# A change to a kernel

A Trainium2 kernel in raw Bass. Each change is traced through the code before it is run; then its result is given, and at the end why.

## The inputs

From the reference program:

~~~python
kernel_name = 'mk_sandwich_d1_jaxref_r4_3aec03'
~~~

The reference program's inputs, by name, type and shape:

~~~text
L0_attn_x: float32 [8, 512, 512]
L0_attn_W_DKV: float32 [512, 128]
L0_attn_b_DKV: float32 [128]
L0_attn_W_DQ: float32 [512, 128]
L0_attn_b_DQ: float32 [128]
L0_attn_W_UK: float32 [128, 512]
L0_attn_b_UK: float32 [512]
L0_attn_W_UV: float32 [128, 512]
L0_attn_b_UV: float32 [512]
L0_attn_W_UQ: float32 [128, 512]
L0_attn_b_UQ: float32 [512]
L0_attn_W_KR: float32 [512, 32]
L0_attn_b_KR: float32 [32]
L0_attn_W_QR: float32 [512, 32]
L0_attn_b_QR: float32 [32]
L0_attn_W_O: float32 [512, 512]
L0_attn_b_O: float32 [512]
L0_ffn_router_weight: float32 [16, 512]
L0_ffn_e_bias: float32 [16]
L0_ffn_w_up: float32 [16, 512, 256]
L0_ffn_w_down: float32 [16, 256, 512]
L0_ffn_shared_up: float32 [512, 1024]
L0_ffn_shared_down: float32 [1024, 512]
~~~

## The kernel

This version passes the check below.

~~~python
from contextlib import ExitStack
import concourse.bass as bass
from concourse import mybir
F32 = mybir.dt.float32
F32R = mybir.dt.float32r
I32 = mybir.dt.int32
ALU = mybir.AluOpType
ACT = mybir.ActivationFunctionType
AX = mybir.AxisListType
P = 128
D = 512
B = 8
S = 512
T = B * S
NT = T // P
H = 16
HD = 32
LAT = 128
E = 16
FI = 256
SI = 1024
NTILE = (2 * T - E) // P + E
NROW = NTILE * P
EPS = 1e-5
SCALE = 1.0 / (HD ** 0.5)
class Plan:
    ENGINES = ("tensor", "vector", "scalar", "gpsimd", "sync")
    def __init__(self, new_sem):
        self.new_sem = new_sem
        self.queue = {e: [] for e in self.ENGINES}
        self.sem = {e: new_sem("s_" + e) for e in self.ENGINES}
        self.count = {e: 0 for e in self.ENGINES}
        self.dma_sem = {}
        self.dma_count = {}
        self.at = {}
    def op(self, engine, fn, waits=(), done=None):
        self.queue[engine].append((fn, tuple(waits), done is not None and (self.sem[engine], 1)))
        if done is not None:
            self.count[engine] += 1
            self.at[done] = (self.sem[engine], self.count[engine])
    def dma(self, engine, sem, copies, waits=(), done=None):
        if sem not in self.dma_sem:
            self.dma_sem[sem] = self.new_sem("d_" + sem)
            self.dma_count[sem] = 0
        for n, fn in enumerate(copies):
            self.queue[engine].append((fn, tuple(waits) if n == 0 else (), (self.dma_sem[sem], 16)))
            self.dma_count[sem] += 16
        if done is not None:
            self.at[done] = (self.dma_sem[sem], self.dma_count[sem])
    def last(self, name):
        out = []
        for e in ("tensor", "vector", "scalar", "gpsimd"):
            if self.count[e]:
                self.at[f"{name} {e}"] = (self.sem[e], self.count[e])
                out.append(f"{name} {e}")
        for s, c in self.dma_count.items():
            self.at[f"{name} {s}"] = (self.dma_sem[s], c)
            out.append(f"{name} {s}")
        return out
    def run(self, engine, eng):
        reached = {}
        for fn, waits, inc in self.queue[engine]:
            for w in waits:
                if w is None:
                    continue
                sem, value = self.at[w]
                if reached.get(sem.name, 0) < value:
                    eng.wait_ge(sem, value)
                    reached[sem.name] = value
            ins = fn(eng)
            if inc:
                ins.then_inc(*inc)
class Ring:
    def __init__(self, n):
        self.n, self.k, self.held = n, 0, [None] * n
    def next(self, reader):
        i = self.k % self.n
        self.k += 1
        before, self.held[i] = self.held[i], reader
        return i, before
class Carve:
    def __init__(self, room):
        self.room, self.at = room, 0
    def __call__(self, shape, dtype=F32):
        size = 1
        for d in shape[1:]:
            size *= d
        a = self.room[0:shape[0], self.at:self.at + size]
        self.at += size
        if dtype != F32:
            a = a.bitcast(dtype)
        if len(shape) == 3:
            a = a.rearrange("p (a b) -> p a b", b=shape[2])
        if len(shape) == 4:
            a = a.rearrange("p (a b c) -> p a b c", b=shape[2], c=shape[3])
        return a
def placer(nc, stack, tag):
    n = [0]
    def place(shape, dtype=F32):
        n[0] += 1
        return stack.enter_context(nc.sbuf_tensor(f"{tag}{n[0]}", shape, dtype))[:]
    return place
def variance(pl, tag, mv, w, waits):
    pl.op("vector", lambda e: e.tensor_scalar(w[:, 0, :], mv[:, :, 1], EPS, None, ALU.add), waits, f"{tag} ve")
def root(pl, tag, w):
    pl.op("scalar", lambda e: e.activation(w[:, 1, :], w[:, 0, :], ACT.Sqrt), [f"{tag} ve"], f"{tag} sq")
def inverse_root(pl, tag, w):
    ve, s0, r0, t, r = (w[:, i, :] for i in range(5))
    pl.op("vector", lambda e: e.reciprocal(r0, s0), [f"{tag} sq"], f"{tag} r0")
    pl.op("vector", lambda e: e.tensor_tensor(t, r0, r0, ALU.mult), [f"{tag} r0"], f"{tag} t1")
    pl.op("vector", lambda e: e.tensor_tensor(t, t, ve, ALU.mult), [f"{tag} t1"], f"{tag} t2")
    pl.op("vector", lambda e: e.tensor_scalar(t, t, -0.5, 1.5, ALU.mult, ALU.add), [f"{tag} t2"], f"{tag} t3")
    pl.op("vector", lambda e: e.tensor_tensor(r, r0, t, ALU.mult), [f"{tag} t3"], f"{tag} rstd")
def offset(pl, tag, mv, w):
    pl.op("vector", lambda e: e.scalar_tensor_tensor(out=w[:, 3, :], in0=mv[:, :, 0], scalar=-1.0, in1=w[:, 4, :],
                                                     op0=ALU.mult, op1=ALU.mult), [f"{tag} rstd"], f"{tag} off")
def nested(pl, waits, engines):
    for n in engines:
        pl.queue[n].append((lambda e: e.nop(), tuple(waits), False))
def loader(pl):
    def raw(a):
        return a.bitcast(F32) if a.dtype == F32R else a
    def load(eng, sem, pairs, done, waits=()):
        pl.dma(eng, sem, [lambda e, o=o, i=i: e.dma_start(raw(o), raw(i)) for o, i in pairs], waits, done)
    return load
def program(nc, ins, out):
    x_d = ins["L0_attn_x"].rearrange("b (t p) d -> b p t d", p=P)
    out_d = out.rearrange("b s d -> (b s) d")
    dram = lambda n, shape: nc.dram_tensor(n, shape, F32).ap()
    x1_d, h_d, sh_d = (dram(n, [T, D]) for n in ("x1_scratch", "h_scratch", "sh_scratch"))
    yp_d = dram("yp_scratch", [NROW, D])
    id_d = dram("id_scratch", [NTILE, P])
    hT_d = dram("hT_scratch", [B, P, 4, S])
    kq_d = dram("kq_scratch", [3, P, 4, S])
    with ExitStack() as ctx:
        pl = Plan(lambda name: ctx.enter_context(nc.semaphore(name)))
        sb = lambda n, s: ctx.enter_context(nc.sbuf_tensor(n, s, F32))
        ident = sb("ident", [P, P])
        lg = sb("lg", [P, NT, E])
        banks = [ctx.enter_context(nc.psum_tensor(f"bank{i}", [P, S], F32)) for i in range(8)]
        pl.dma("sync", "ident", [lambda e: e.dma_start(ident[:], ins["c_ident"])], done="ident")
        with ExitStack() as st:
            tail = attention(pl, ins, placer(nc, st, "a"), banks, ident, lg, x_d, x1_d, h_d, hT_d, kq_d)
        with ExitStack() as st:
            parts = feed_forward(pl, ins, placer(nc, st, "f"), banks, ident, lg, tail, out_d, h_d, hT_d, sh_d, id_d, yp_d)
        with ExitStack() as st:
            combine(pl, placer(nc, st, "c"), x1_d, yp_d, out_d, *parts)
        nested(pl, pl.last("end"), ["sync"])
        block = ctx.enter_context(nc.Block())
        @block.tensor
        def _(e):
            pl.run("tensor", e)
        @block.vector
        def _(e):
            pl.run("vector", e)
        @block.scalar
        def _(e):
            pl.run("scalar", e)
        @block.gpsimd
        def _(e):
            pl.run("gpsimd", e)
        @block.sync
        def _(e):
            pl.run("sync", e)
def attention(pl, ins, tile, banks, ident, lg, x_d, x1_d, h_d, hT_d, kq_d):
    NG = 4
    NU = B * NG
    NP = 8
    RS = 3
    xt = tile([P, 4, D])
    xnT = tile([P, 4, S])
    v = tile([P, 2, 4, D])
    KR = tile([P, 2, 4, S], F32R)
    pt = tile([P, NP, S])
    QR = tile([P, 2, 2, S], F32R)
    Kc = tile([P, RS, 4, S], F32R)
    Qc = tile([P, RS, 4, S], F32R)
    kq = tile([P, 4, S], F32R)
    acc = tile([P, 4, S])
    wdkv = tile([P, 4, LAT])
    wdq = tile([P, 4, LAT])
    wr = tile([P, 4, 2 * HD])
    wuk = tile([P, D])
    wuq = tile([P, D])
    wuv = tile([P, D])
    wo = tile([P, 4, D])
    rwT = tile([P, 4, E])
    pe = tile([2 * HD, S])
    bdkv = tile([P, 1])
    bdq = tile([P, 1])
    br = tile([2 * HD, 1])
    buk = tile([P, NG])
    buq = tile([P, NG])
    buv = tile([P, NG])
    bo = tile([P, D])
    ones = tile([P, HD])
    stats = tile([P, 4, 6])
    mv = tile([P, 4, 2])
    rw = tile([P, 5, 4])
    nstats = tile([P, 2, 4, 6])
    nmv = tile([P, 2, 4, 2])
    nrw = tile([P, 2, 5, 4])
    ckv = tile([P, S])
    cq = tile([P, S])
    krq = tile([2 * HD, S])
    krx = tile([P, 2, S], F32R)
    mx = tile([P, 4, 4])
    ctxT = tile([P, NG, S])
    yb = tile([P, 4, D])
    xb = tile([P, 4, D])
    hs = tile([P, 4, S])
    SC, MX, MS, CT = banks[0:2], banks[2:5], banks[5:7], banks[7]
    ms, mxr, scr, ptr = Ring(2), Ring(3), Ring(2), Ring(NP)
    load = loader(pl)
    col = lambda name: ins[name].rearrange("(p o) -> p o", o=1)
    w4 = lambda n: ins[n].rearrange("(k p) n -> p k n", p=P)
    for i in range(4):
        load("sync", f"x{i}", [(xt[:, i, :], x_d[0, :, i, :])], f"x 0 {i}")
    load("scalar", "w1", [
        (wdkv[:], w4("L0_attn_W_DKV")), (wdq[:], w4("L0_attn_W_DQ")),
        (wr[:, :, 0:HD], w4("L0_attn_W_KR")), (wr[:, :, HD:], w4("L0_attn_W_QR")),
        (bdkv[:], col("L0_attn_b_DKV")), (bdq[:], col("L0_attn_b_DQ")),
        (br[0:HD, :], col("L0_attn_b_KR")), (br[HD:, :], col("L0_attn_b_QR")),
        (pe[0:HD, :], ins["c_pe"]), (pe[HD:, :], ins["c_pe"])], "w1")
    load("sync", "w2", [
        (wuk[:], ins["L0_attn_W_UK"]), (wuq[:], ins["L0_attn_W_UQ"]), (wuv[:], ins["L0_attn_W_UV"]),
        (buk[:], ins["L0_attn_b_UK"]), (buq[:], ins["L0_attn_b_UQ"]),
        (buv[:], ins["L0_attn_b_UV"]), (xb[0:4, :, :], ins["c_sel"])], "w2")
    load("sync", "w3", [(bo[:], ins["L0_attn_b_O"].partition_broadcast(P)),
                        (wo[:], w4("L0_attn_W_O")), (rwT[:], w4("c_rwT"))], "w3")
    pl.op("gpsimd", lambda e: e.memset(ones[:], 1.0), done="ones")
    for z in range(2):
        pl.op("vector", lambda e, z=z: e.tensor_copy(KR[64:68, z, :, :], xb[0:4, :, :]), ["w2"], f"KR sel {z}")
    def front_load(b):
        if b < B:
            load("sync", "x", [(xt[:], x_d[b])], f"x {b}", [f"xT {b - 1}"])
    def front_norm(b):
        t = f"n{b}"
        def stat(half):
            for i in (2 * half, 2 * half + 1):
                pl.op("vector", lambda e, i=i: e.bn_stats(stats[:, i, :], xt[:, i, :]), [f"x {b} {i}" if b == 0 else f"x {b}"],
                      f"{t} st{i}")
            for i in (2 * half, 2 * half + 1):
                pl.op("vector", lambda e, i=i: e.bn_aggr(mv[:, i, :], stats[:, i, :]), [f"{t} st{i}"], f"{t} mv{i}")
            if half:
                variance(pl, t, mv, rw, [f"{t} mv{i}" for i in range(4)])
        def apply(half):
            if half == 0:
                inverse_root(pl, t, rw)
                offset(pl, t, mv, rw)
            for i in (2 * half, 2 * half + 1):
                pl.op("scalar", lambda e, i=i: e.activation(xt[:, i, :], xt[:, i, :], ACT.Identity, bias=rw[:, 3, i:i + 1],
                                                            scale=rw[:, 4, i:i + 1]), [f"{t} off"], f"xn {b} {i}")
        return [lambda: stat(0), lambda: stat(1), lambda: root(pl, t, rw), lambda: apply(0), lambda: apply(1)]
    def front_transpose(b, k):
        ev = f"xnT {b} {k}"
        m, free = ms.next(ev)
        for i in range(4):
            pl.op("tensor", lambda e, i=i: e.transpose(MS[m][:, i * P:(i + 1) * P], xt[:, i, k * P:(k + 1) * P], ident[:]),
                  [free, f"xn {b} {i}", "ident"], f"xTp {b} {k}" if i == 3 else None)
        if k == 3:
            pl.at[f"xT {b}"] = pl.at[f"xTp {b} 3"]
        pl.op("scalar", lambda e: e.copy(xnT[:, k, :], MS[m][:]), [f"xTp {b} {k}", b and f"r {b - 1}" or None], ev)
    def front_proj(b, what):
        w, bias, dst = {"kv": (wdkv, bdkv, ckv), "q": (wdq, bdq, cq), "r": (wr, br, krq)}[what]
        n = 2 * HD if what == "r" else LAT
        ev = f"c{what} {b}"
        m, free = ms.next(ev)
        for k in range(4):
            pl.op("tensor", lambda e, k=k: e.matmul(MS[m][0:n, :], w[:, k, :], xnT[:, k, :], start=k == 0, stop=k == 3),
                  [free, f"xnT {b} {k}", "w1"], f"{what} {b}" if k == 3 else None)
        if what != "r":
            old = [f"U {NG * b - 1} mm", f"v {b - 1} mm"] if b else []
            pl.op("scalar", lambda e: e.activation(dst[:], MS[m][:], ACT.Identity, bias=bias[:]), [f"{what} {b}"] + old, ev)
            return
        pl.op("vector", lambda e: e.scalar_tensor_tensor(out=krq[:], in0=MS[m][0:n, :], scalar=bias[:], in1=pe[:],
                                                         op0=ALU.add, op1=ALU.mult),
              [f"r {b}", "w1", b and f"krl {b - 1}" or None], ev)
        z = b % 2
        used = [f"stack {NG * (b - 2) + 3}", f"KR {b - 2}"] if b >= 2 else []
        pl.op("vector", lambda e: e.tensor_copy(krx[0:64, z, :], krq[:]), [ev] + used, f"krh {b}")
        pl.op("vector", lambda e: e.tensor_tensor(krx[64:128, z, :], krq[:], krx[0:64, z, :], ALU.subtract),
              [f"krh {b}"], f"krl {b}")
        rep = lambda r, k: krx[r:r + HD, z, :].unsqueeze(1).broadcast_to([HD, k, S])
        load("sync", f"KR{z}", [(KR[0:HD, z, :, :], rep(0, 4)), (KR[HD:2 * HD, z, :, :], rep(64, 4)),
                                (QR[0:HD, z, :, :], rep(96, 2)), (QR[HD:2 * HD, z, :, :], rep(32, 2))], f"KR {b}",
             [f"krl {b}"] + ([f"sc {NG * (b - 2) + 3} 3 3"] if b >= 2 else []))
    def front_v(b, i):
        ev = f"v {b} {i}"
        m, free = ms.next(ev)
        mm = f"v {b} mm" if i == 3 else f"vm {b} {i}"
        pl.op("tensor", lambda e: e.matmul(MS[m][:], ckv[:, i * P:(i + 1) * P], wuv[:], start=True, stop=True),
              [free, f"ckv {b}", "w2"], mm)
        pl.op("scalar", lambda e: e.copy(v[:, b % 2, i, :], MS[m][:]),
              [mm] + ([f"pv {NG * (b - 2) + 3} 3"] if b >= 2 else []), ev)
    def stack(u):
        b, g, z = u // NG, u % NG, u % RS
        y = b % 2
        def half(n, what, w, c, bias):
            ev = f"{what}lo {u}"
            mm = f"U {u} mm" if what == "q" else f"Uk {u}"
            m, free = ms.next(ev)
            pl.op("tensor", lambda e: e.matmul(MS[m][:], w[:, g * P:(g + 1) * P], c[:], start=True, stop=True),
                  [free, f"ckv {b}", f"cq {b}", "w2"], mm)
            hi, lo = kq[:, 2 * n, :], kq[:, 2 * n + 1, :]
            pl.op("scalar", lambda e: e.activation(hi, MS[m][:], ACT.Identity, bias=bias[:, g:g + 1]),
                  [mm, u and f"kq {u - 1}" or None], f"{what}hi {u}")
            pl.op("vector", lambda e: e.scalar_tensor_tensor(
                out=lo, in0=MS[m][:], scalar=bias[:, g:g + 1], in1=hi, op0=ALU.add, op1=ALU.subtract),
                [f"{what}hi {u}"], ev)
        def send():
            free = [f"sc {u - RS} 3 3"] if u >= RS else []
            load("sync", f"kq{z}", [(kq_d[z], kq[:])], f"kq {u}", [f"klo {u}", f"qlo {u}", u >= RS and f"stack {u - RS}" or None])
            rep = lambda r: krx[r:r + HD, y, :].unsqueeze(1).broadcast_to([HD, 4, S])
            load("sync", f"st{z}", [(Kc[96:128, z, :, :], rep(0)), (Qc[96:128, z, :, :], rep(32))], f"rope {u}",
                 [f"krl {b}"] + free)
            part = lambda n: kq_d[z, :, n, :].rearrange("(j p) s -> p j s", j=4)
            load("sync", f"st{z}", [(t[HD * k:HD * k + HD, z, :, :], part(n)) for t, k, n in (
                (Kc, 0, 0), (Kc, 1, 0), (Kc, 2, 1), (Qc, 0, 2), (Qc, 1, 3), (Qc, 2, 2))], f"stack {u}", [f"kq {u}"] + free)
        return [lambda: half(0, "k", wuk, ckv, buk), lambda: half(1, "q", wuq, cq, buq), send]
    def top(u, j, i):
        z = u % RS
        m, free = mxr.next(f"mx {u} {j} {i}")
        pl.op("tensor", lambda e: e.matmul(MX[m][:], Qc[:, z, j, i * P:(i + 1) * P], Kc[:, z, j, :], start=True, stop=True),
              [free, f"stack {u}"], f"mxm {u} {j} {i}")
        pl.op("vector", lambda e: e.tensor_reduce(mx[:, i, j:j + 1], MX[m][:], AX.X, ALU.max),
              [f"mxm {u} {j} {i}", u and f"mtp {u - 1}" or None], f"mx {u} {j} {i}")
    def top_rows(u):
        b = u // NG
        m, free = ms.next(f"m {u}")
        for i in range(4):
            pl.op("tensor", lambda e, i=i: e.transpose(MS[m][0:4, i * P:(i + 1) * P], mx[:, i, :], ident[:]),
                  [free, f"mx {u} 3 3"], f"mtp {u}" if i == 3 else None)
        pl.op("scalar", lambda e: e.mul(QR[64:68, b % 2, u % 2, :], MS[m][0:4, :], -1.0),
              [f"mtp {u}", u >= 2 and f"sc {u - 2} 3 3" or None], f"m {u}")
    held = {}
    def scores(u, i, j):
        b, z = u // NG, u % RS
        m, free = scr.next(f"ex {u} {i} {j}")
        last = f"sc {u} {i} {j}"
        pl.op("tensor", lambda e: e.matmul(SC[m][:], Kc[:, z, j, i * P:(i + 1) * P], Qc[:, z, j, :], start=True, stop=False),
              [free, f"stack {u}"])
        pl.op("tensor", lambda e: e.matmul(SC[m][:], KR[0:68, b % 2, j, i * P:(i + 1) * P], QR[0:68, b % 2, u % 2, :],
                                           start=False, stop=True), [f"m {u}", f"KR {b}", "KR sel 1"], last)
        p, used = ptr.next((f"pv {u} {i}", f"ac {u} {max(i, 1)} {j}"))
        held[u, i, j] = p
        pl.op("scalar", lambda e: e.activation(pt[:, p, :], SC[m][:], ACT.Exp, scale=SCALE), [last, *(used or ())],
              f"ex {u} {i} {j}")
        if i:
            a = pt[:, held[u, 0, j], :] if i == 1 else acc[:, j, :]
            pl.op("gpsimd", lambda e: e.tensor_tensor(acc[:, j, :], a, pt[:, p, :], ALU.add),
                  [f"ex {u} {i} {j}", f"ac {u} {i - 1} {j}" if i > 1 else (u and (f"cx {u - 1}" if j == 3 else f"den {u - 1}") or None)],
                  f"ac {u} {i} {j}")
    def values(u, i):
        b, g = u // NG, u % NG
        for j in range(4):
            h = 4 * g + j
            p = held[u, i, j]
            pl.op("tensor", lambda e, p=p, j=j, h=h: e.matmul(CT[HD * j:HD * j + HD, :], v[:, b % 2, i, h * HD:h * HD + HD],
                                                              pt[:, p, :], start=i == 0, stop=i == 3),
                  [f"ex {u} {i} {j}", f"v {b} {i}", u and f"ctxc {u - 1}" or None], f"pv {u} {i}" if j == 3 else None)
    rden = acc[:, 3, :]
    def normalise(u):
        b, g = u // NG, u % NG
        def total():
            m, free = ms.next(f"rd {u}")
            for j in range(4):
                pl.op("tensor", lambda e, j=j: e.matmul(MS[m][HD * j:HD * j + HD, :], ones[:], acc[:, j, :], start=True, stop=True),
                      [free, f"ac {u} 3 {j}", "ones"], f"den {u}" if j == 3 else None)
            pl.op("scalar", lambda e: e.copy(rden, MS[m][:]), [f"den {u}"], f"rd {u}")
        def part(n):
            cut = slice(n * P, (n + 1) * P)
            pl.op("vector", lambda e: e.reciprocal(rden[:, cut], rden[:, cut]), [f"rd {u}"], f"rden {u} {n}")
            pl.op("vector", lambda e: e.tensor_tensor(ctxT[:, g, cut], ctxT[:, g, cut], rden[:, cut], ALU.mult),
                  [f"ctxc {u}", f"rden {u} {n}"], f"cx {u}" if n == 3 else f"cxp {u} {n}")
        return [total] + [lambda n=n: part(n) for n in range(4)]
    def keep(u):
        b, g = u // NG, u % NG
        pl.op("scalar", lambda e: e.copy(ctxT[:, g, :], CT[:]), [f"pv {u} 3", b and f"o {b - 1}" or None], f"ctxc {u}")
    def project(b, i):
        ev = f"y {b} {i}"
        m, free = ms.next(ev)
        mm = f"o {b}" if i == 3 else f"om {b} {i}"
        for g in range(NG):
            pl.op("tensor", lambda e, g=g: e.matmul(MS[m][:], ctxT[:, g, i * P:(i + 1) * P], wo[:, g, :],
                                                    start=g == 0, stop=g == 3),
                  [free, f"cx {NG * b + 3}", "w3"], mm if g == 3 else None)
        pl.op("vector", lambda e: e.tensor_tensor(yb[:, i, :], MS[m][:], bo[:], ALU.add),
              [mm, "bias"] + ([f"h2s {b - 1}", f"hTp {b - 1} 3"] if b else []), ev)
    x1v = x1_d.rearrange("(b t p) d -> b p t d", p=P, t=4)
    hv = h_d.rearrange("(b t p) d -> b p t d", p=P, t=4)
    def again(b):
        old = [f"x1s {b - 1}", f"h {b - 1} 3"] if b else ["KR sel 1"]
        load("sync", "x2", [(xb[:], x_d[b])], f"x2 {b}", old)
    def norm(b, part):
        def stat(half):
            tt = f"l{b} {part}"
            for i in (2 * half, 2 * half + 1):
                pl.op("vector", lambda e, i=i: e.bn_stats(nstats[:, part, i, :], (xb if part else yb)[:, i, :]),
                      [f"x1 {b} {i}" if part else f"y {b} {i}"], f"{tt} st{i}")
            for i in (2 * half, 2 * half + 1):
                pl.op("vector", lambda e, i=i: e.bn_aggr(nmv[:, part, i, :], nstats[:, part, i, :]), [f"{tt} st{i}"], f"{tt} mv{i}")
            if half:
                variance(pl, tt, nmv[:, part], nrw[:, part], [f"{tt} mv{i}" for i in range(4)])
        def apply(half):
            tt = f"l{b} {part}"
            if half == 0:
                inverse_root(pl, tt, nrw[:, part])
                offset(pl, tt, nmv[:, part], nrw[:, part])
            for i in (2 * half, 2 * half + 1):
                r, o = nrw[:, part, 4, i:i + 1], nrw[:, part, 3, i:i + 1]
                src = (xb if part else yb)[:, i, :]
                pl.op("scalar", lambda e, i=i, r=r, o=o, src=src: e.activation(yb[:, i, :], src, ACT.Identity, bias=o, scale=r),
                      [f"{tt} off", f"x1 {b} {i}" if part else f"l{b} 0 mv{i}"], f"h {b} {i}" if part else f"yn {b} {i}")
                if part == 0:
                    pl.op("gpsimd", lambda e, i=i: e.tensor_tensor(xb[:, i, :], yb[:, i, :], xb[:, i, :], ALU.add),
                          [f"yn {b} {i}", f"x2 {b}"], f"x1 {b} {i}")
            if half and part == 0:
                load("sync", "x1s", [(x1v[b], xb[:])], f"x1s {b}", [f"x1 {b} 3"])
            if half and part:
                load("sync", "h2s", [(hv[b], yb[:])], f"h2s {b}", [f"h {b} 3"])
        return [lambda: stat(0), lambda: stat(1), lambda: root(pl, f"l{b} {part}", nrw[:, part]), lambda: apply(0), lambda: apply(1)]
    def turn(b, k):
        ev = f"hT {b} {k}"
        m, free = ms.next(ev)
        for i in range(4):
            pl.op("tensor", lambda e, i=i: e.transpose(MS[m][:, i * P:(i + 1) * P], yb[:, i, k * P:(k + 1) * P], ident[:]),
                  [free, f"h {b} {i}"], f"hTp {b} {k}" if i == 3 else None)
        pl.op("scalar", lambda e: e.copy(hs[:, k, :], MS[m][:]),
              [f"hTp {b} {k}"] + ([f"lgm {b - 1}", f"hTs {b - 1}"] if b else []), ev)
        if k == 3:
            load("sync", "hTs", [(hT_d[b], hs[:])], f"hTs {b}", [ev])
    def route(b):
        m, free = ms.next(f"lg {b}")
        for i in range(4):
            for k in range(4):
                pl.op("tensor", lambda e, i=i, k=k: e.matmul(MS[m][:, i * E:(i + 1) * E], hs[:, k, i * P:(i + 1) * P],
                                                             rwT[:, k, :], start=k == 0, stop=k == 3),
                      [free, f"hT {b} {k}", "w3"], f"lgm {b}" if i == 3 and k == 3 else None)
        pl.op("vector", lambda e: e.tensor_copy(lg[:, 4 * b:4 * b + 4, :], MS[m][:, 0:4 * E].rearrange("p (t e) -> p t e", e=E)),
              [f"lgm {b}"], f"lg {b}")
    def after(b):
        return ([lambda i=i: project(b, i) for i in range(4)], norm(b, 0), norm(b, 1),
                [lambda k=k: turn(b, k) for k in range(4)] + [lambda: route(b)])
    def before(b):
        return ([lambda k=k: front_transpose(b, k) for k in range(4)],
                [lambda w=w: front_proj(b, w) for w in ("kv", "q", "r")], [lambda i=i: front_v(b, i) for i in range(4)])
    def mixed(a, b):
        out = []
        for i in range(max(len(a), len(b))):
            out += a[i:i + 1] + b[i:i + 1]
        return out
    for f in front_norm(0):
        f()
    m, free = ms.next("bias")
    for g in range(NG):
        pl.op("tensor", lambda e, g=g: e.matmul(MS[m][:], buv[:, g:g + 1].broadcast_to([P, P]), wo[:, g, :], start=g == 0, stop=g == 3),
              ["w2", "w3"], "bias mm" if g == 3 else None)
    pl.op("vector", lambda e: e.tensor_tensor(bo[:], bo[:], MS[m][:], ALU.add), ["bias mm"], "bias")
    for k in range(4):
        front_transpose(0, k)
    for w in ("kv", "q", "r"):
        front_proj(0, w)
    for f in stack(0) + stack(1):
        f()
    front_load(1)
    for i in range(4):
        front_v(0, i)
    for j in range(4):
        for i in range(4):
            top(0, j, i)
    top_rows(0)
    for f in front_norm(1):
        f()
    for u in range(NU):
        b, g = u // NG, u % NG
        if g == 0 and b:
            again(b - 1)
        if g == 2:
            front_load(b + 2)
        mine = after(b - 1)[g] if b else []
        if g < 3:
            other = before(b + 1)[g] if b + 1 < B else []
        else:
            other = front_norm(b + 2) if b + 2 < B else []
        fill = mixed(normalise(u - 1) if u else [], (stack(u + 2) if u + 2 < NU else []) + other[0:1]) + mixed(mine, other[1:])
        tops = [(j, i) for j in range(4) for i in range(4)] if u + 1 < NU else []
        nt = nf = 0
        for step in range(16):
            i, j = divmod(step, 4)
            scores(u, i, j)
            while nt < len(tops) and nt < (step + 1) * 5 // 4:
                top(u + 1, *tops[nt])
                nt += 1
            if j == 3 and i:
                values(u, i - 1)
            if step == 13 and tops:
                top_rows(u + 1)
            while nf < len(fill) and (nf * 16 < len(fill) * (step + 1)):
                fill[nf]()
                nf += 1
        values(u, 3)
        keep(u)
    again(B - 1)
    return normalise(NU - 1) + sum(after(B - 1), [])
def feed_forward(pl, ins, tile, banks, ident, lg, tail, out_d, h_d, hT_d, sh_d, id_d, yp_d):
    NH = 2
    FIRST = 4
    LATER = 6
    LAST = NTILE - 1
    su = tile([P, 4, SI])
    hT = tile([P, NH, 4, S])
    sd = tile([P, 8, D])
    aT = tile([P, 8, S])
    ar = tile([P, 2, S])
    so = tile([P, 2, D])
    wup = tile([P, E, 4, FI])
    wdn = tile([P, E, 2, D])
    te = tile([1, NTILE + 1], I32)
    sl1 = tile([P, NT], I32)
    sl2 = tile([P, NT], I32)
    g1 = tile([P, NT])
    g2 = tile([P, NT])
    tok = tile([P, NT])
    ids = tile([NTILE, P])
    idx = tile([P, NTILE], I32)
    UP, DN, TR, T2 = banks[0:2], banks[2:4], (banks[4], banks[7]), banks[5:7]
    upr, dnr, arr, sor, htr = Ring(2), Ring(2), Ring(2), Ring(2), Ring(NH)
    load = loader(pl)
    shv = sh_d.rearrange("(t p) d -> t p d", p=P)
    ypv = yp_d.rearrange("(t p) d -> t p d", p=P)
    last_scores, last_values = f"sc {4 * B - 1} 3 3", f"pv {4 * B - 1} 3"
    over = [f"lg {B - 1}", f"x1s {B - 1}", f"h2s {B - 1}", f"hTs {B - 1}"]
    slot = {}
    def fetch(b):
        if b < B:
            slot[b], used = htr.next(f"up {b} 7")
            load("sync", f"hT{slot[b]}", [(hT[:, slot[b], :, :], hT_d[b])], f"hT2 {b}",
                 [used or (f"pv {4 * B - 5} 3", last_values)[slot[b]], f"hTs {b}"])
    def shared(b, beside, take, rate=1):
        def step():
            for _ in range(rate):
                if beside:
                    beside.pop(0)()
        start = {0: [last_values, f"ac {4 * B - 1} 3 3", f"ex {4 * B - 1} 3 3", f"mx {4 * B - 1} 3 3"],
                 FIRST: [f"ed {LAST}", f"ear {LAST}", f"yo {LAST}"]}.get(b, [])
        for i in range(8):
            m, free = upr.next(f"ar {b} {i}")
            for k in range(4):
                pl.op("tensor", lambda e, m=m, i=i, k=k: e.matmul(UP[m][:], su[:, k, i * P:(i + 1) * P], hT[:, slot[b], k, :],
                                                                  start=k == 0, stop=k == 3),
                      [free, f"hT2 {b}", "su"] + start, f"up {b} {i}" if k == 3 else None)
            r, used = arr.next(f"aT {b} {i}")
            pl.op("scalar", lambda e, m=m, r=r: e.activation(ar[:, r, :], UP[m][:], ACT.Relu),
                  [f"up {b} {i}", used] + start, f"ar {b} {i}")
            pl.op("scalar", lambda e, r=r, i=i: e.activation(aT[:, i, :], ar[:, r, :], ACT.Square),
                  [f"ar {b} {i}", b and f"dn {b - 1} 3" or None], f"aT {b} {i}")
            step()
        fetch(b + NH)
        for i in range(4):
            m, free = dnr.next(f"so {b} {i}")
            for k in range(8):
                pl.op("tensor", lambda e, m=m, i=i, k=k: e.matmul(DN[m][:], aT[:, k, i * P:(i + 1) * P], sd[:, k, :],
                                                                  start=k == 0, stop=k == 7),
                      [free, f"aT {b} {k}", "sd"], f"dn {b} {i}" if k == 7 else None)
            take(b, i, DN[m])
            step()
    def store(b, i, bank):
        r, used = sor.next(f"sos {b} {i}")
        pl.op("scalar", lambda e: e.copy(so[:, r, :], bank[:]), [f"dn {b} {i}", used], f"so {b} {i}")
        load("sync", f"sos{r}", [(shv[4 * b + i], so[:, r, :])], f"sos {b} {i}", [f"so {b} {i}"])
    w_in = lambda n, e_: ins[n][e_].rearrange("(k p) n -> p k n", p=P)
    load("sync", "su", [(su[:], ins["L0_ffn_shared_up"].rearrange("(k p) n -> p k n", p=P))], "su",
         [f"r {B - 1}", f"xT {B - 1}"])
    fetch(0)
    load("sync", "sd", [(sd[:], ins["L0_ffn_shared_down"].rearrange("(k p) n -> p k n", p=P))], "sd", [last_scores])
    fetch(1)
    for f in tail[0:5]:
        f()
    early, late = choose(pl, ins, wdn[:, LATER:, :, :].rearrange("p e k n -> p (e k n)"), load, lg, TR, te, sl1, sl2, g1, g2,
                         over)
    def prepare():
        load("sync", "wdn", [(wdn[:, e_, :, :], w_in("L0_ffn_w_down", e_)) for e_ in range(LATER)], "wdn first", over)
        load("sync", "tok", [(tok, ins["c_tok"])], "tok", over)
        pl.op("gpsimd", lambda e: e.memset(ids, 0.0), over, "ids 0")
        load("sync", "ids0", [(id_d, ids)], "ids zero", ["ids 0"])
        early()
    beside = tail[5:] + [prepare]
    shared(0, beside, store, 2)
    load("sync", "wup", [(wup[:, e_, :, :], w_in("L0_ffn_w_up", e_)) for e_ in range(E)], "wup",
         [last_scores, f"stack {4 * B - 1}", f"cx {4 * B - 1}"])
    beside += [lambda: None] * (9 - len(beside)) + [late]
    shared(1, beside, store)
    load("sync", "wdn2", [(wdn[:, e_, :, :], w_in("L0_ffn_w_down", e_)) for e_ in range(LATER, E)], "wdn", ["sl2", "wdn first"])
    flat = id_d.rearrange("t (p o) -> (t p) o", o=1)
    for t in range(NT):
        pl.dma("gpsimd", "idp", [
            lambda e, t=t, sl=sl: e.indirect_dma_start(flat, bass.IndirectOffsetOnAxis(sl[:, t:t + 1], 0), tok[:, t:t + 1], None)
            for sl in (sl1, sl2)], ["tok", "sl1", "sl2", "ids zero"], f"idp {t}")
    for b in range(2, FIRST):
        shared(b, beside, store)
    for f in beside:
        f()
    load("sync", "ids1", [(ids, id_d)], "ids", [f"idp {NT - 1}"])
    pl.op("tensor", lambda e: e.transpose(T2[0][:, 0:NTILE], ids, ident[0:NTILE, 0:NTILE]), ["ids"] + over, "idT")
    pl.op("vector", lambda e: e.tensor_copy(idx, T2[0][:, 0:NTILE]), ["idT"], "idx")
    b = FIRST - 1
    experts(pl, ident, load, h_d, idx, ypv, wup, wdn, te, TR, T2, UP, DN, aT, ar, so, sor,
            ["idx", f"ar {b} 7", f"aT {b} 7", f"dn {b} 3", f"so {b} 3"])
    return load, shared, FIRST, shv, sl1, sl2, g1, g2
def choose(pl, ins, room, load, lg, TR, te, sl1, sl2, g1, g2, over):
    n = [0]
    prev = list(over)
    def vec(fn, waits=(), done=None):
        name = done or f"choose {n[0]}"
        n[0] += 1
        pl.op("vector", fn, prev + list(waits), name)
        prev[:] = [name]
    room = Carve(room)
    tile = lambda name, shape, rows=P: room([rows] + shape)
    sc, s, msk, eq, oh1, oh2, A, cum, cu2, tmp = (tile(f"b{i}", [NT, E]) for i in range(10))
    tot = tile("tot", [NT, E])
    gs = tile("gs", [NT, 4])
    gm = tile("gm", [NT, 4])
    p4 = [tile(f"p4{i}", [NT * 4, 2]) for i in range(2)]
    q4 = [tile(f"q4{i}", [NT * 4]) for i in range(3)]
    mx = tile("mx", [NT])
    den = tile("den", [NT])
    nte = tile("nte", [2, E])
    cst = tile("cst", [E])
    low = tile("low", [4, 4])
    upp = tile("upp", [4, 4])
    k128 = tile("k128", [NT])
    tid = tile("tid", [NTILE + 1])
    big = tile("big", [E * NT])
    tbig = tile("tbig", [NTILE + 1, E], 1)
    eb = tile("eb", [E])
    tri = tile("tri", [P])
    onesf = tile("onesf", [P])
    tef = tile("tef", [NTILE + 1], 1)
    ntv = tile("ntv", [E])
    shp = [P, NT, E]
    flat = lambda a: a[:].rearrange("p t e -> p (t e)")
    def early():
        pl.op("gpsimd", lambda e: e.memset(onesf[:], 1.0), over, "onesf")
        load("sync", "cc", [(eb[:], ins["L0_ffn_e_bias"].partition_broadcast(P)), (tri[:], ins["c_tri"]),
                            (cst[:], ins["c_desc"].partition_broadcast(P)),
                            (low[:], ins["c_low"].rearrange("a b -> (a b)").partition_broadcast(P).rearrange("p (a b) -> p a b", b=4)),
                            (upp[:], ins["c_upp"].rearrange("a b -> (a b)").partition_broadcast(P).rearrange("p (a b) -> p a b", b=4)),
                            (k128[:], ins["c_k128"].partition_broadcast(P)),
                            (tid[:], ins["c_tid"].partition_broadcast(P))], "cc", over)
        pl.op("scalar", lambda e: e.activation(sc[:], lg[:], ACT.Sigmoid), prev, "sig")
        vec(lambda e: e.tensor_tensor(s[:], sc[:], eb[:].unsqueeze(1).broadcast_to(shp), ALU.add), ["sig", "cc"])
        pr = s[:].rearrange("p t (g h c) -> p (t g) h c", g=4, c=2)
        vec(lambda e: e.tensor_tensor(p4[0][:], pr[:, :, :, 0], pr[:, :, :, 1], ALU.max))
        vec(lambda e: e.tensor_tensor(p4[1][:], pr[:, :, :, 0], pr[:, :, :, 1], ALU.min))
        vec(lambda e: e.tensor_tensor(q4[0][:], p4[0][:, :, 0], p4[0][:, :, 1], ALU.max))
        vec(lambda e: e.tensor_tensor(q4[1][:], p4[0][:, :, 0], p4[0][:, :, 1], ALU.min))
        vec(lambda e: e.tensor_tensor(q4[2][:], p4[1][:, :, 0], p4[1][:, :, 1], ALU.max))
        vec(lambda e: e.tensor_tensor(q4[1][:], q4[1][:], q4[2][:], ALU.max))
        vec(lambda e: e.tensor_tensor(gs[:].rearrange("p t g -> p (t g)"), q4[0][:], q4[1][:], ALU.add))
        s44 = [P, NT, 4, 4]
        t4 = tmp[:].rearrange("p t (i j) -> p t i j", j=4)
        e4 = eq[:].rearrange("p t (i j) -> p t i j", j=4)
        gi = gs[:].unsqueeze(3).broadcast_to(s44)
        gj = gs[:].unsqueeze(2).broadcast_to(s44)
        vec(lambda e: e.tensor_tensor(t4, gj, gi, ALU.is_gt))
        vec(lambda e: e.tensor_tensor(e4, gj, gi, ALU.is_ge))
        vec(lambda e: e.tensor_tensor(t4, t4, upp[:].unsqueeze(1).broadcast_to(s44), ALU.mult))
        vec(lambda e: e.tensor_tensor(e4, e4, low[:].unsqueeze(1).broadcast_to(s44), ALU.mult))
        vec(lambda e: e.tensor_tensor(t4, t4, e4, ALU.add))
        vec(lambda e: e.tensor_reduce(gm[:], t4, AX.X, ALU.add))
        vec(lambda e: e.tensor_scalar(gm[:], gm[:], 1.5, None, ALU.is_lt))
        vec(lambda e: e.tensor_tensor(msk[:].rearrange("p t (g c) -> p t g c", c=4), s[:].rearrange("p t (g c) -> p t g c", c=4),
                                      gm[:].unsqueeze(3).broadcast_to(s44), ALU.mult))
        for oh, g in ((oh1, g1), (oh2, g2)):
            vec(lambda e: e.tensor_reduce(mx[:], msk[:], AX.X, ALU.max))
            vec(lambda e: e.tensor_tensor(eq[:], msk[:], mx[:].unsqueeze(2).broadcast_to(shp), ALU.is_equal))
            vec(lambda e: e.tensor_tensor(eq[:], eq[:], cst[:].unsqueeze(1).broadcast_to(shp), ALU.mult))
            vec(lambda e: e.tensor_reduce(mx[:], eq[:], AX.X, ALU.max))
            vec(lambda e, oh=oh: e.tensor_tensor(oh[:], eq[:], mx[:].unsqueeze(2).broadcast_to(shp), ALU.is_equal))
            vec(lambda e, oh=oh: e.tensor_tensor(tmp[:], oh[:], sc[:], ALU.mult))
            vec(lambda e, g=g: e.tensor_reduce(g[:], tmp[:], AX.X, ALU.add))
            if oh is oh1:
                vec(lambda e: e.scalar_tensor_tensor(out=msk[:], in0=oh1[:], scalar=-3.0e38, in1=msk[:], op0=ALU.mult, op1=ALU.add))
        vec(lambda e: e.tensor_tensor(den[:], g1[:], g2[:], ALU.add))
        vec(lambda e: e.tensor_scalar(den[:], den[:], 1e-20, None, ALU.add))
        vec(lambda e: e.reciprocal(den[:], den[:]))
        vec(lambda e: e.tensor_tensor(g1[:], g1[:], den[:], ALU.mult))
        vec(lambda e: e.tensor_tensor(g2[:], g2[:], den[:], ALU.mult), done="weights")
        vec(lambda e: e.tensor_tensor(A[:], oh1[:], oh2[:], ALU.add), done="A")
    def late():
        m0, m1 = 0, 1
        pl.op("tensor", lambda e: e.matmul(TR[m0][:], tri[:], flat(A), start=True, stop=True), ["A", "cc", f"ctxc {4 * B - 1}", f"mx {4 * B - 1} 3 3"], "prefix mm")
        pl.op("tensor", lambda e: e.matmul(TR[m1][:], onesf[:], flat(A), start=True, stop=True), ["A", "onesf"], "total mm")
        vec(lambda e: e.tensor_copy(flat(tot), TR[m1][:]), ["total mm"], "total")
        a, c = cum, cu2
        vec(lambda e: e.tensor_copy(flat(cum), flat(tot)))
        for sh in (1, 2, 4, 8, 16):
            vec(lambda e, a=a, c=c, sh=sh: e.tensor_tensor(c[:, sh:, :], a[:, sh:, :], a[:, :NT - sh, :], ALU.add))
            vec(lambda e, a=a, c=c, sh=sh: e.tensor_copy(c[:, :sh, :], a[:, :sh, :]))
            a, c = c, a
        bv = big[:].rearrange("p (e k) -> p e k", k=NT)
        vec(lambda e: e.tensor_tensor(bv, a[:, NT - 1, :].unsqueeze(2).broadcast_to([P, E, NT]),
                                      k128[:].unsqueeze(1).broadcast_to([P, E, NT]), ALU.is_gt))
        x, y = 0, 1
        vec(lambda e: e.tensor_reduce(ntv[:], bv, AX.X, ALU.add))
        vec(lambda e: e.tensor_copy(nte[:, 0, :], ntv[:]))
        for sh in (1, 2, 4, 8):
            vec(lambda e, x=x, y=y, sh=sh: e.tensor_tensor(nte[:, y, sh:], nte[:, x, sh:], nte[:, x, :E - sh], ALU.add))
            vec(lambda e, x=x, y=y, sh=sh: e.tensor_copy(nte[:, y, :sh], nte[:, x, :sh]))
            x, y = y, x
        s1 = [1, NTILE + 1, E]
        vec(lambda e: e.tensor_tensor(tbig[:], nte[0:1, x, :].unsqueeze(1).broadcast_to(s1),
                                      tid[0:1, :].unsqueeze(2).broadcast_to(s1), ALU.is_le))
        vec(lambda e: e.tensor_reduce(tef[:], tbig[:], AX.X, ALU.add))
        vec(lambda e: e.tensor_scalar(tef[:], tef[:], float(E - 1), float(4 * FI), ALU.min, ALU.mult))
        vec(lambda e: e.tensor_copy(te[:], tef[:]), done="te")
        vec(lambda e: e.tensor_tensor(nte[:, y, :], nte[:, x, :], ntv[:], ALU.subtract))
        vec(lambda e: e.tensor_scalar(nte[:, y, :], nte[:, y, :], float(P), None, ALU.mult))
        vec(lambda e: e.tensor_tensor(flat(a), flat(a), flat(tot), ALU.subtract))
        vec(lambda e: e.tensor_tensor(a[:], a[:], nte[:, y, :].unsqueeze(1).broadcast_to(shp), ALU.add))
        vec(lambda e: e.tensor_tensor(flat(a), flat(a), TR[m0][:], ALU.add), ["prefix mm"], "prefix")
        for oh, sl, nm in ((oh1, sl1, "sl1"), (oh2, sl2, "sl2")):
            vec(lambda e, oh=oh: e.tensor_tensor(tmp[:], oh[:], a[:], ALU.mult))
            vec(lambda e: e.tensor_reduce(mx[:], tmp[:], AX.X, ALU.add))
            vec(lambda e, sl=sl: e.tensor_copy(sl[:], mx[:]), done=nm)
    return early, late
def experts(pl, ident, load, h_d, idx, ypv, wup, wdn, te, TR, T2, UP, DN, room, ar, yo, yor, before):
    ht, htr = room[:, 0:3, :], Ring(3)
    hTt = room[:, 3:5, :]
    aT = room[:, 5, :].rearrange("p (z f) -> p z f", z=2)
    av = ar[:, :, FI:]
    ar = ar[:, :, 0:FI]
    hbuf = {}
    def fetch(i):
        k, used = htr.next(f"eT {i}")
        hbuf[i] = k
        pl.dma("gpsimd", f"ht{k}", [
            lambda e: e.indirect_dma_start(ht[:, k, :], None, h_d, bass.IndirectOffsetOnAxis(idx[:, i:i + 1], 0))],
            [used] + (before if i < 3 else []), f"ht {i}")
    for i in range(3):
        fetch(i)
    wu = wup[:].rearrange("p e k n -> p (e k n)")
    wd = wdn[:].rearrange("p e k n -> p (e k n)")
    reg = {}
    def turn(i):
        z = i % 2
        for k in range(4):
            pl.op("tensor", lambda e, k=k: e.transpose(TR[z][:, k * P:(k + 1) * P], ht[:, hbuf[i], k * P:(k + 1) * P], ident[:]),
                  [f"ht {i}", f"hTt {i - 2}" if i >= 2 else "prefix"], f"eT {i}" if k == 3 else None)
        pl.op("scalar", lambda e: e.copy(hTt[:, z, :], TR[z][:]), [f"eT {i}", f"eu {i - 2}" if i >= 2 else None], f"hTt {i}")
        if i + 3 < NTILE:
            fetch(i + 3)
    def up(i):
        z = i % 2
        def go(e, k):
            if k == 0:
                reg[i] = e.value_load(te[0:1, i:i + 1], min_val=0, max_val=(E - 1) * 4 * FI)
            return e.matmul(UP[z][:, 0:FI], hTt[:, z, k * P:(k + 1) * P], wu[:, bass.ds(reg[i] + k * FI, FI)],
                            start=k == 0, stop=k == 3)
        for k in range(4):
            pl.op("tensor", lambda e, k=k: go(e, k), [f"hTt {i}", "te", "wup"] + ([f"ear {i - 2}"] if i >= 2 else before),
                  f"eu {i}" if k == 3 else None)
        pl.op("scalar", lambda e: e.activation(ar[:, z, :], UP[z][:, 0:FI], ACT.Relu), [f"eu {i}", f"eav {i - 2}" if i >= 2 else None],
              f"ear {i}")
        pl.op("vector", lambda e: e.tensor_tensor(av[:, z, :], ar[:, z, :], ar[:, z, :], ALU.mult),
              [f"ear {i}", f"eT2 {i - 2}" if i >= 2 else None], f"eav {i}")
    def turn2(i):
        z = i % 2
        for k in range(2):
            pl.op("tensor", lambda e, k=k: e.transpose(T2[z][:, k * P:(k + 1) * P], av[:, z, k * P:(k + 1) * P], ident[:]),
                  [f"eav {i}", f"eaT {i - 2}" if i >= 2 else "idx"], f"eT2 {i}" if k == 1 else None)
        pl.op("vector", lambda e: e.tensor_copy(aT[:, z, :], T2[z][:, 0:FI]), [f"eT2 {i}", f"ed {i - 2}" if i >= 2 else None], f"eaT {i}")
    def down(i):
        z = i % 2
        for k in range(2):
            pl.op("tensor", lambda e, k=k: e.matmul(DN[z][:], aT[:, z, k * P:(k + 1) * P], wd[:, bass.ds(reg[i] + k * D, D)],
                                                    start=k == 0, stop=k == 1),
                  [f"eaT {i}", "wdn", f"yo {i - 2}" if i >= 2 else None], f"ed {i}" if k == 1 else None)
        r, used = yor.next(f"yps {i}")
        pl.op("scalar", lambda e: e.copy(yo[:, r, :], DN[z][:]), [f"ed {i}", used], f"yo {i}")
        load("sync", f"yps{r}", [(ypv[i], yo[:, r, :])], f"yps {i}", [f"yo {i}"])
    for i in range(NTILE + 3):
        if i < NTILE:
            turn(i)
        if 0 <= i - 1 < NTILE:
            up(i - 1)
        if 0 <= i - 2 < NTILE:
            turn2(i - 2)
        if 0 <= i - 3 < NTILE:
            down(i - 3)
def combine(pl, tile, x1_d, yp_d, out_d, load, shared, first, shv, sl1, sl2, g1, g2):
    R = 8
    over = [f"ed {NTILE - 1}", f"yps {NTILE - 2}", f"yps {NTILE - 1}"]
    tile([P, 9 * 4 * S])
    ya, yc, x1, sh = (tile([P, R, D]) for _ in range(4))
    stats = tile([P, R, 6])
    mv = tile([P, R, 1, 2])
    rw = tile([P, R, 5, 1])
    x1v = x1_d.rearrange("(t p) d -> t p d", p=P)
    outv = out_d.rearrange("(t p) d -> t p d", p=P)
    early = 4 * first
    order = []
    for b in range(first, B):
        order += list(range(4 * (b - first), 4 * (b - first) + 4)) + list(range(4 * b, 4 * b + 4))
    place = {t: n for n, t in enumerate(order)}
    def gather(n):
        if n >= NT:
            return
        t, z = order[n], n % R
        old = over + ([f"cs {order[n - R]}"] if n >= R else [])
        for w, sl in ((ya, sl1), (yc, sl2)):
            pl.dma("gpsimd", f"cg{z}", [lambda e, w=w, sl=sl: e.indirect_dma_start(
                w[:, z, :], None, yp_d, bass.IndirectOffsetOnAxis(sl[:, t:t + 1], 0))], old, f"cg {t}")
        load("sync", f"cx{z}", [(x1[:, z, :], x1v[t])], f"cxl {t}", old)
        if t < early:
            load("sync", f"csh{z}", [(sh[:, z, :], shv[t])], f"csh {t}", old)
    def add(t, base, ready):
        z = place[t] % R
        for w, g, src, before, name in ((ya, g1, base, [ready, f"cg {t}"], f"cf {t}"), (yc, g2, sh[:, z, :], [f"cf {t}"], f"cf2 {t}")):
            old = [f"cs {order[place[t] - R]}"] if place[t] >= R else over
            pl.op("vector", lambda e, w=w, g=g, src=src: e.scalar_tensor_tensor(
                out=sh[:, z, :], in0=w[:, z, :], scalar=g[:, t:t + 1], in1=src, op0=ALU.mult, op1=ALU.add), before + old, name)
        pl.op("vector", lambda e: e.bn_stats(stats[:, z, :], sh[:, z, :]), [f"cf2 {t}"], f"cst {t}")
        pl.op("vector", lambda e: e.bn_aggr(mv[:, z, 0, :], stats[:, z, :]), [f"cst {t}"], f"cmv {t}")
        variance(pl, f"c{t}", mv[:, z], rw[:, z], [f"cmv {t}"])
    def finish(t):
        z = place[t] % R
        root(pl, f"c{t}", rw[:, z])
        inverse_root(pl, f"c{t}", rw[:, z])
        pl.op("vector", lambda e: e.tensor_scalar(sh[:, z, :], sh[:, z, :], mv[:, z, 0, 0:1], rw[:, z, 4, 0:1],
                                                  ALU.subtract, ALU.mult), [f"c{t} rstd"], f"cn {t}")
        pl.op("vector", lambda e: e.tensor_tensor(x1[:, z, :], x1[:, z, :], sh[:, z, :], ALU.add),
              [f"cn {t}", f"cxl {t}"], f"co {t}")
        load("sync", f"cs{z}", [(outv[t], x1[:, z, :])], f"cs {t}", [f"co {t}"])
    for n in range(R):
        gather(n)
    late = []
    def settle():
        for t in late:
            finish(t)
            gather(place[t] + R)
        late.clear()
    def take(b, i, bank):
        t = 4 * b + i
        settle()
        add(t, bank[:], f"dn {b} {i}")
        pl.at[f"so {b} {i}"] = pl.at[f"cf {t}"]
        late.append(t)
    def early_tile(t):
        settle()
        add(t, sh[:, place[t] % R, :], f"csh {t}")
        late.append(t)
    for b in range(first, B):
        beside = [settle] + [lambda t=t: early_tile(t) for t in range(4 * (b - first), 4 * (b - first) + 4)]
        shared(b, [f for s in beside for f in (s, lambda: None)][0:-1], take)
    settle()
_INS = ["L0_attn_x", "L0_attn_W_DKV", "L0_attn_b_DKV", "L0_attn_W_DQ", "L0_attn_b_DQ", "L0_attn_W_UK", "L0_attn_b_UK",
        "L0_attn_W_UV", "L0_attn_b_UV", "L0_attn_W_UQ", "L0_attn_b_UQ", "L0_attn_W_KR", "L0_attn_b_KR", "L0_attn_W_QR",
        "L0_attn_b_QR", "L0_attn_W_O", "L0_attn_b_O", "L0_ffn_e_bias", "L0_ffn_w_up",
        "L0_ffn_w_down", "L0_ffn_shared_up", "L0_ffn_shared_down"]
def _constants():
    import math
    import numpy as np
    pos = np.arange(S, dtype=np.float32)[:, None]
    div = np.exp(np.arange(0, HD, 2, dtype=np.float32) * np.float32(-math.log(10000.0) / HD))
    pe = np.zeros((S, HD), np.float32)
    pe[:, 0::2] = np.sin(pos * div)
    pe[:, 1::2] = np.cos(pos * div)
    one = np.ones((4, 4), np.float32)
    return {
        "c_ident": np.eye(P, dtype=np.float32),
        "c_pe": np.ascontiguousarray(pe.T),
        "c_tri": np.triu(np.ones((P, P), np.float32), 1),
        "c_desc": np.arange(E, 0, -1).astype(np.float32),
        "c_low": np.tril(one, -1),
        "c_upp": np.triu(one, 1),
        "c_k128": (P * np.arange(NT)).astype(np.float32),
        "c_tok": np.arange(T, dtype=np.float32).reshape(NT, P).T.copy(),
        "c_sel": np.ascontiguousarray(np.broadcast_to(np.eye(4, dtype=np.float32)[:, :, None], (4, 4, S))),
        "c_tid": np.arange(NTILE + 1).astype(np.float32),
    }
def kernel(**inputs):
    import numpy as np
    import concourse.bacc as bacc
    from concourse.bass_utils import run_bass_kernel_spmd
    nc = bacc.Bacc("TRN2", target_bir_lowering=False, num_devices=1)
    given = {n: np.ascontiguousarray(inputs[n]) for n in _INS}
    given["c_rwT"] = np.ascontiguousarray(np.asarray(inputs["L0_ffn_router_weight"]).T)
    for n in ("L0_attn_b_UK", "L0_attn_b_UQ", "L0_attn_b_UV"):
        given[n] = np.ascontiguousarray(given[n].reshape(D // P, P).T)
    given.update(_constants())
    arrays, aps = {}, {}
    for n, a in given.items():
        arrays[f"in_{n}"] = a
        aps[n] = nc.dram_tensor(f"in_{n}", a.shape, mybir.dt.from_np(a.dtype), kind="ExternalInput").ap()
    out = nc.dram_tensor("out_0", (B, S, D), F32, kind="ExternalOutput").ap()
    program(nc, aps, out)
    r = run_bass_kernel_spmd(nc, [arrays], core_ids=[0])
    return r.results[0]["out_0"]
~~~

## The check

Each version is built for the chip and then run in the instruction-level simulator with its race detector on. The run must end, and the outputs must be finite and agree with the reference within bounds. A version can fail by a data race, a semaphore race, a deadlock, NaN or inf, wrong values, a read of memory that it has not written, or a refusal by the build. The simulator fills memory that was never written with NaN and refuses most reads of bytes that still belong to an earlier tile.

## Change 1, to the kernel above

~~~diff
--- before.py
+++ after.py
@@ -371,8 +371,9 @@
         def part(n):
             cut = slice(n * P, (n + 1) * P)
             pl.op("vector", lambda e: e.reciprocal(rden[:, cut], rden[:, cut]), [f"rd {u}"], f"rden {u} {n}")
-            pl.op("vector", lambda e: e.tensor_tensor(ctxT[:, g, cut], ctxT[:, g, cut], rden[:, cut], ALU.mult),
-                  [f"ctxc {u}", f"rden {u} {n}"], f"cx {u}" if n == 3 else f"cxp {u} {n}")
+            if n == 3:
+                pl.op("gpsimd", lambda e: e.tensor_tensor(ctxT[:, g, :], ctxT[:, g, :], rden, ALU.mult),
+                      [f"ctxc {u}", f"rden {u} {n}"], f"cx {u}")
         return [total] + [lambda n=n: part(n) for n in range(4)]
     def keep(u):
         b, g = u // NG, u % NG
@@ -452,11 +453,6 @@
         return out
     for f in front_norm(0):
         f()
-    m, free = ms.next("bias")
-    for g in range(NG):
-        pl.op("tensor", lambda e, g=g: e.matmul(MS[m][:], buv[:, g:g + 1].broadcast_to([P, P]), wo[:, g, :], start=g == 0, stop=g == 3),
-              ["w2", "w3"], "bias mm" if g == 3 else None)
-    pl.op("vector", lambda e: e.tensor_tensor(bo[:], bo[:], MS[m][:], ALU.add), ["bias mm"], "bias")
     for k in range(4):
         front_transpose(0, k)
     for w in ("kv", "q", "r"):
@@ -466,6 +462,11 @@
     front_load(1)
     for i in range(4):
         front_v(0, i)
+    m, free = ms.next("bias")
+    for g in range(NG):
+        pl.op("tensor", lambda e, g=g: e.matmul(MS[m][:], buv[:, g:g + 1].broadcast_to([P, P]), wo[:, g, :], start=g == 0, stop=g == 3),
+              [free, "w2", "w3"], "bias mm" if g == 3 else None)
+    pl.op("vector", lambda e: e.tensor_tensor(bo[:], bo[:], MS[m][:], ALU.add), ["bias mm"], "bias")
     for j in range(4):
         for i in range(4):
             top(0, j, i)
@@ -489,16 +490,16 @@
         for step in range(16):
             i, j = divmod(step, 4)
             scores(u, i, j)
-            while nt < len(tops) and nt < (step + 1) * 5 // 4:
+            while nt < len(tops) and nt < (step + 1) * 16 // 15:
                 top(u + 1, *tops[nt])
                 nt += 1
             if j == 3 and i:
                 values(u, i - 1)
-            if step == 13 and tops:
-                top_rows(u + 1)
             while nf < len(fill) and (nf * 16 < len(fill) * (step + 1)):
                 fill[nf]()
                 nf += 1
+        if tops:
+            top_rows(u + 1)
         values(u, 3)
         keep(u)
     again(B - 1)
~~~

### Trace

1. The diff, hunk by hunk.
   - Hunk 1: in `normalise.part`, the four vector multiplies of `ctxT[:, g, cut]` by `rden[:, cut]` (names `cxp u n`, and `cx u` for n = 3) become one gpsimd multiply over 512 columns, queued when n == 3 under the name `cx u`. The reciprocals stay on vector. Buffers: `ctxT`, and `rden = acc[:, 3, :]`. Semaphore: `cx u` moves from `s_vector` to `s_gpsimd`.
   - Hunks 2 and 3: the bias matmuls and the vector add into `bo` move from before `front_transpose(0, 0)` to after `front_v(0, 3)`, with `free` added as a wait. This shifts the `ms` ring.
   - Hunk 4: the pace of `top` changes from `*5//4` to `*16//15`, and `top_rows(u + 1)` moves from step 13 to after the 16 steps.

2. Hunk 1, operands. `ctxT[:, g, :]` and `rden` are both [128, 512] float32 in SBUF. GpSimd cannot reach PSUM, as the Trainium skill says in "PSUM — Partial Sum Buffer", and no PSUM operand appears here. The operation is legal. Each core works on its own partitions, and both inputs come from vector and scalar through semaphores.

3. Hunk 1, inputs. The operation waits for `ctxc u` (scalar, from `keep`) and `rden u 3`. Are the reciprocals n = 0 to 2 covered? They precede n = 3 on vector, each raises `s_vector` on completion, and the wait needs the count of `rden u 3`, which includes their increments. This is covered.

4. Hunk 1, who waits for `cx`. `project` waits for `cx {4b+3}` on tensor, and the `wup` load waits for `cx 31` on sync. The third reader is in `scores`, on gpsimd itself: for i == 1 and j == 3 with u > 0, the write `acc[:, 3, :]` waits for `cx {u - 1}`. Producer and waiter now share the gpsimd queue. Is the producer queued ahead of the waiter?

5. The emission order for u = 1 (b = 0, g = 1).
   - `normalise(0)` has 5 entries (total, p0 to p3).
   - `stack(3)` has 3 entries, and `other[0:1]` is one of the three `front_proj` entries.
   - `mixed` gives: total, k, p0, q, p1, send, p2, kv, p3. So p3, which queues `cx 0`, is fill index 8.
   - `mine` is [] because b = 0, and `other[1:]` has 2 entries, so len(fill) = 11.
   - Entry 8 is emitted when `8*16 < 11*(step + 1)`: at step 10, 128 < 121 is false. At step 11, 128 < 132 is true.
   - `scores(1, 1, 3)` is called at step 7, four steps earlier.

6. The numbers on `s_gpsimd`. `ones` is 1. Trip u = 0 queues `ac` for i = 1, 2, 3, giving 12 operations, counts 2 to 13. Trip u = 1 queues `ac 1 1 0`, `ac 1 1 1`, `ac 1 1 2` as 14, 15, 16, then `ac 1 1 3` as 17. Steps 8 to 11 queue `ac 1 2 0` to `ac 1 2 3` as 18 to 21 (`scores` comes before the fill in a step). Then `cx 0` is 22. No other gpsimd work falls between: the x1 additions in `norm` need `after(b - 1)`, hence b ≥ 1.

7. What `Plan.run` does with this. The names are looked up in `self.at` after all queues are complete, so `cx 0` resolves without an error to (`s_gpsimd`, 22). Ahead of operation 17, gpsimd gets `eng.wait_ge(sem, value)` with 22. The semaphore can reach only 16 there, because operations 17 to 22 all lie behind this wait on the same stream. Does another engine raise `s_gpsimd`? `op` attaches `self.sem[engine]` only for its own engine, and DMAs use `d_` semaphores, so nobody else does. The wait can never be met.

8. Could another trip have hidden the problem, and could `reached` skip the wait? `reached` for `s_gpsimd` on gpsimd holds at most 15 from `ac` waits, and no wait in trip 0 reaches 22, so the wait is emitted. For later trips `cx u-1` must be emitted by the end of step 6, needing 8*16 < 7*len(fill), thus len ≥ 19. A middle trip has 9 + 4 + 3 = 16 (g = 0), 9 + 5 + 2 = 16 (g = 1), 9 + 5 + 3 = 17 (g = 2), 9 + 5 + 4 = 18 (g = 3). The last trips, without `stack` or `other`, are shorter: u = 31 has 5 + 5 = 10 entries. There p3 is index 4, and 64 < 70 at step 6 puts it ahead of the waiter. The cycle is certain from u = 1, long before that.

9. The old form had no such loop: `cx` was produced on vector, whose queue does not depend on `ac u 1 3` ahead of p3 of the same trip. In the new form the stall spreads: `ac 1 3 3` never comes, so `den 1` cannot issue, and the final `end` waits on sync are never met.

10. Hunks 2 and 3. The ring has served 4 transposes, 3 projections, 4 stack halves and 4 `front_v` calls, so the bias takes k = 15, slot 1. Its previous holder is k = 13, `v 0 2`, and `free` waits for that evacuation. The lambdas read `m` from `attention`, which is not reassigned afterwards (the helpers have their own `m`), so slot 1 stands. The next user of slot 1 waits for `bias`, and `project` waits for it too. `bo` and `wo` come with `w3`. No fault.

11. Hunk 4. `(step+1)*16//15` gives 1 at step 0, 8 at step 7, 14 at step 13 and 16 at step 14, so all 16 tops are queued inside the loop. `top_rows(u + 1)` then follows `mx u+1 3 3`, and `scores(u + 1, 0, 0)` comes later still on tensor. `QR` slot (u+1)%2 waits for `sc u-1 3 3`, already queued. This closes.

12. Weighing. No build rule is touched and no unordered access comes earlier. The first failure is the gpsimd stream waiting at operation 17 for value 22 of its own semaphore, on every schedule. The forecast is a deadlock.

Verdict before the run: it deadlocks (chance of passing: 2 in 100).

### Result

The version deadlocked.

~~~text
DeadlockException: Deadlock detected!
simulate(): machine quiescent with 72 timeline(s) still parked — deadlock:
  core 0 I-12620: parked on SemWait { wait: SyncWait { sync_type: semaphore, id: 103, ant_name: Some("s_gpsimd"), wait_mode: sem_ge_imm, wait_value: Some(17), wait_reg: None }, receive_overhead_ns: 8 }
  core 0 I-15682: parked on SemWait { wait: SyncWait { sync_type: semaphore, id: 103, ant_name: Some("s_gpsimd"), wait_mode: sem_ge_imm, wait_value: Some(22), wait_reg: None }, receive_overhead_ns: 35 }
[cut]
~~~

## Trying a fix

Steps 5 to 8 found it: the second line's 22 is `cx 0`, awaited by `ac 1 1 3` ahead of it on gpsimd. The first line's 17 is that `ac 1 1 3`, which `ex 1 2 3` awaits on scalar. `normalise` must be queued before step 7.

~~~diff
--- before.py
+++ after.py
@@ -485,5 +485,5 @@
         else:
             other = front_norm(b + 2) if b + 2 < B else []
-        fill = mixed(normalise(u - 1) if u else [], (stack(u + 2) if u + 2 < NU else []) + other[0:1]) + mixed(mine, other[1:])
+        fill = (normalise(u - 1) if u else []) + (stack(u + 2) if u + 2 < NU else []) + other[0:1] + mixed(mine, other[1:])
         tops = [(j, i) for j in range(4) for i in range(4)] if u + 1 < NU else []
         nt = nf = 0
~~~

The last part becomes fill index 4. The shortest lists, at u = 30 and 31, hold 10 entries, so 64 < 70 queues `cx` at step 6; u = 1 has 11. Every `cx u-1` then precedes `ac u 1 3`. The stack halves still precede the `kv` projection that overwrites `ckv`. The `ms` ring order shifts, but its releases are still named earlier. The remaining risk is an overlap hidden by the first stop; a pass is likely. Chance of passing: 90 in 100.

The patched version passed the check.

The pass confirms the new queue order: from u = 1 on, with at least 10 fill entries, entry 4 is queued by step 6. The list at u = 0 is shorter, with 7 entries, but it holds no `normalise`. The patch does not shift the `ms` ring order, contrary to the forecast above: `total`, the stack halves and the later entries take their slots in the same order as in change 1, and `top_rows` still follows the whole list. It does not prove the moved bias or the later `top_rows` alone, and the patched version was not run on a chip. The patch cures the fault without a new wait and keeps change 1. It gives up the interleaving of `normalise` with the stack halves. By the code, queueing `normalise(u - 1)` before the step loop would also serve; that was not run.

## Why change 1 failed

`Plan.run` emits each wait ahead of its instruction, in queue order, so a wait on an engine's own semaphore needs its producer earlier in that queue. Before the change, vector raised `cx`, from a queue of its own. A chip would hang too: the Trainium skill, in "Debugging Trainium Hangs", lists unsatisfiable semaphore waits as a cause (not run).

The trace in hindsight. The forecast of a deadlock was right, and steps 5 to 7 decided it. Step 8's "at most 15" holds as a bound; the value held ahead of operation 17 is 9, from `ac 0 3 3` waiting for `ac 0 2 3`. Its fill lengths 16, 16, 17, 18 recount, and so does the need for 19. The ring count in step 10 (k = 15, slot 1, previous holder `v 0 2`) and the pace in step 11 also recount. The patched version keeps the bias move and the later `top_rows`, which supports steps 10 and 11.

To carry over. When an operation moves to another engine, list every waiter on its name. For a waiter on the new engine, compare queue positions: if the producer is queued behind it in the same in-order stream, the wait can never be met. Follow the waits of the operations queued ahead of the moved one as well, since a cycle can also close through another engine's queue.
